# Two stacked masked graph-attention layers over groups of four graphs

A Trainium2 kernel in raw Bass, and a series of changes to it. Each change is traced through the code, then its result is given.

Layer 0 runs two passes, A and B, over groups of four graphs: each iteration `t` works on pass A of group `t`, pass B of group `t - 1`, the front normalisation of group `t + 1` and the output of group `t - 2`. Sync loads and stores, the tensor engine transposes and multiplies into PSUM banks, scalar and vector empty those banks, and gpsimd builds masks, inverses and low halves. Weights and activations are split into a high and a low part; six weight blocks of layer 0 are staged in working buffers and split by the vector engine at `t == 0`. PSUM banks form rings: `jobs` gives each product a bank and a use number, and a `full` and an `empty` semaphore per bank count those uses. Layer 1 follows with the same kind of pipeline, and inside a layer the order between engines rests on counted semaphore waits.

## The inputs

The reference program's inputs, by name, type and shape:

~~~text
x: float32 [128, 128, 384]
adj: float32 [128, 128, 128]
L0_gnn_W_left: float32 [2, 384, 384]
L0_gnn_W_right: float32 [2, 384, 384]
L0_gnn_W_lin: float32 [2, 384, 384]
L0_gnn_b_lin: float32 [2, 384]
L0_gnn_ln_a: float32 [2, 384]
L0_gnn_ln_b: float32 [2, 384]
L1_gnn_W_left: float32 [384, 384]
L1_gnn_b_left: float32 [384]
L1_gnn_W_self: float32 [384, 384]
L1_gnn_b_self: float32 [384]
L1_gnn_W_right: float32 [384, 384]
L1_gnn_b_right: float32 [384]
L1_gnn_gamma: float32 [384]
L1_gnn_beta: float32 [384]
~~~

## The kernel

This version passes the check below. Parts that the changes do not touch are left out, as marked.

~~~python
from contextlib import ExitStack
import concourse.bass as bass
from concourse import mybir
F32 = mybir.dt.float32
F32R = mybir.dt.float32r
ALU = mybir.AluOpType
ACT = mybir.ActivationFunctionType
AX_X = mybir.AxisListType.X
P = 128
G = 4
A, B = 0, 1
def psum_jobs(order, banks, rounds, extra=0):
    return {job: ((extra + m) % banks, rounds + (extra + m) // banks + 1) for m, job in enumerate(order)}
def l0_phase(nc, x, adj, adj_t, w_left, w_right, w_lin_t, b_lin, ln_cols, ln_a1, ln_b1, x2):
    n_graphs, S, H = x.shape
    groups = n_graphs // G
    KC = H // P
    GS = G * S
    HV = H + 2
    LN_EPS = 1e-5
    SIGMA_EPS = 1e-3
    SUM_EPS = 1e-10
    TEMPER = float(H) ** 0.5
    UNBIAS = H / (H - 1.0)
    NUMBERS = (-0.5, 0.5, -1.0, LN_EPS, UNBIAS, SIGMA_EPS)
    RSQRT, SQRT, RECIP, N_LN_EPS, N_UNBIAS, N_SIGMA_EPS = range(6)
    assert S == P and H % P == 0
    with ExitStack() as ctx:
        def sb(name, shape, dt=F32):
            return ctx.enter_context(nc.sbuf_tensor(name, shape, dt))
        def sem(name):
            return ctx.enter_context(nc.semaphore("l0_" + name))
        def sems(name, n=2):
            return [sem(f"{name}{i}") for i in range(n)]
        w_hi = [[sb(f"w_hi{s}{w}", [P, KC, H], F32R) for w in range(3)] for s in (A, B)]
# ... lines 36 to 53 left out
        pt_lo = sb("pt_lo", [P, KC, 2, GS], F32R)
        val = sb("val", [P, G, H])
        val_hi = sb("val_hi", [P, G, HV], F32R)
        val_lo = sb("val_lo", [P, G, HV], F32R)
        um = sb("um", [P, 2, G, S])
        eu = sb("eu", [P, G, S])
        eu_hi = sb("eu_hi", [P, G, S], F32R)
        eu_lo = sb("eu_lo", [P, G, S], F32R)
        c = [sb(f"c{s}", [P, G, HV]) for s in (A, B)]
        rsum = [sb(f"rsum{s}", [P, 2, G]) for s in (A, B)]
        stats = [sb(f"stats{s}", [P, G, 6]) for s in (A, B, 2)]
        mv = [sb(f"mv{s}", [P, G, 2]) for s in (A, B, 2)]
        inv = [sb(f"inv{s}", [P, 4, G]) for s in (A, B, 2)]
        pp = [ctx.enter_context(nc.psum_tensor(f"pp{i}", [P, 512], F32)) for i in range(3)]
        pq = [ctx.enter_context(nc.psum_tensor(f"pq{i}", [P, 512], F32)) for i in range(5)]
        p_full, p_empty = sems("p_full", 3), sems("p_empty", 3)
        q_full, q_empty = sems("q_full", 5), sems("q_empty", 5)
        ident_zero, ident_ready = sem("ident_zero"), sem("ident_ready")
        consts_loaded = sem("consts_loaded")
        consts_set = sem("consts_set")
        w_loaded, w_hi_ready, w_ready = sems("w_loaded"), sem("w_hi_ready"), sem("w_ready")
        x_loaded, xres_loaded, x2_stored = sem("x_loaded"), sem("xres_loaded"), sem("x2_stored")
        adj_loaded = sems("adj_loaded")
        masks_ready = sems("masks_ready")
        z_ready = sems("z_ready")
        ht_lo_ready = sems("ht_lo_ready")
        pt_hi_ready = sems("pt_hi_ready")
        val_hi_ready, val_lo_ready = sems("val_hi_ready"), sems("val_lo_ready")
        scores_summed, exp_ready = sems("scores_summed"), sems("exp_ready")
        e_ready, e_hi_ready, e_lo_ready = sems("e_ready"), sems("e_hi_ready"), sems("e_lo_ready")
        rsum_eps, rsum_ready, c_scaled = sems("rsum_eps"), sems("rsum_ready"), sems("c_scaled")
        bn_ready, mv_ready = sems("bn_ready", 3), sems("mv_ready", 3)
        inv_step, inv_ready = sems("inv_step", 3), sems("inv_ready", 3)
        fin_z, fin_a, fin_b, x2_ready = sem("fin_z"), sem("fin_a"), sem("fin_b"), sem("x2_ready")
        x_g = x.rearrange("(g b) s h -> g s b h", b=G)
        x2_g = x2.rearrange("(g b) s h -> g s b h", b=G)
        adj_g = adj.rearrange("(g b) i j -> g i b j", b=G)
        adj_t_g = adj_t.rearrange("(g b) j i -> g j b i", b=G)
        def jobs(t, a, b, n, f):
            order_p, order_q = [], []
            if a:
                order_p += [("pt", A, j) for j in range(2 * KC)]
            if f:
                order_q += [("ctx", B, i) for i in range(G)]
            if b:
                order_p += [("ht", B, k) for k in range(KC)]
            if a:
                order_q += [("val", A, 0), ("val", A, 1), ("u", A, 0), ("u", A, 1), ("val", A, 2), ("val", A, 3)]
            if b:
                order_p += [("pt", B, j) for j in range(2 * KC)]
            if a:
                order_q += [("ctx", A, i) for i in range(G)]
            if b:
                order_q += [("u", B, 0), ("u", B, 1)] + [("val", B, i) for i in range(G)]
            if n:
                order_p += [("ht", A, k) for k in range(KC)]
            if isinstance(t, int):
                n_a, n_b = min(t, groups) if t > 0 else 0, max(0, min(t - 1, groups))
                n_n, n_f = min(t + 1, groups), max(0, t - 2)
                rounds_q, extra_q = divmod(10 * n_a + 6 * n_b + 4 * n_f, 5)
                return {**psum_jobs(order_p, 3, 2 * n_a + 3 * n_b + n_n),
                        **psum_jobs(order_q, 5, rounds_q, extra_q)}
            return {**psum_jobs(order_p, 3, 6 * t - 2), **psum_jobs(order_q, 5, 4 * t - 3, 1)}
        def bank_of(job, table):
            ring = (pp, p_full, p_empty) if job[0] in ("ht", "pt") else (pq, q_full, q_empty)
            n, use = table[job]
            return ring[0][n], ring[1][n], ring[2][n], use
        def run(engine, iteration):
            def flags(t):
                return 0 <= t < groups, 1 <= t <= groups, -1 <= t < groups - 1, 2 <= t <= groups + 1
            for t in range(-1, 3):
                iteration(t, *flags(t))
            with engine.Fori(3, groups - 1) as t:
                iteration(t, True, True, True, True)
            for t in range(groups - 1, groups + 2):
                iteration(t, *flags(t))
        block = ctx.enter_context(nc.Block())
        @block.sync
        def _(sp):
            def load_x(g):
                sp.dma_start(xin[:], x_g[g]).then_inc(x_loaded, 16)
            def load_adj(s, g):
                sp.dma_start(adj_tr[s][:], adj_t_g[g]).then_inc(adj_loaded[s], 16)
                sp.dma_start(adj_n[s][:], adj_g[g]).then_inc(adj_loaded[s], 16)
            load_x(0)
            sp.dma_start(cols[:], ln_cols).then_inc(consts_loaded, 16)
            sp.dma_start(bias[:], b_lin.partition_broadcast(P)).then_inc(consts_loaded, 16)
            sp.dma_start(a1[:], ln_a1.partition_broadcast(P)).then_inc(consts_loaded, 16)
            sp.dma_start(b1[:], ln_b1.partition_broadcast(P)).then_inc(consts_loaded, 16)
            for n, (s, w) in enumerate((s, w) for s in (A, B) for w in range(3)):
                staging = (val, xres)[n % 2]
                src = (w_left, w_right, w_lin_t)[w][s].rearrange("(k p) n -> p k n", p=P)
                if n >= 2:
                    sp.wait_ge(w_ready, n - 1)
                sp.dma_start(staging[:, 0:KC, :], src).then_inc(w_loaded[n % 2], 16)
            def iteration(t, a, b, n, f):
                at = isinstance(t, int)
                if n and not (at and t < 0):
                    sp.wait_ge(ht_lo_ready[A], KC * (t + 1))
                    load_x(t + 1)
                if a:
                    if not at or t >= 1:
                        sp.wait_ge(e_ready[A], t)
                    load_adj(A, t)
                if b:
                    if not at or t >= 2:
                        sp.wait_ge(e_ready[B], t - 1)
                    load_adj(B, t - 1)
                if f:
                    sp.wait_ge(x2_ready, t - 1)
                    sp.dma_start(x2_g[t - 2], xres[:]).then_inc(x2_stored, 16)
                    sp.wait_ge(x2_stored, 16 * (t - 1))
                if b:
                    if at and t == 1:
                        sp.wait_ge(w_ready, 6)
                    sp.dma_start(xres[:], x_g[t - 1]).then_inc(xres_loaded, 16)
            run(sp, iteration)
        @block.tensor
        def _(pe):
            def open_bank(job, table):
                bank, full, empty, use = bank_of(job, table)
                if not isinstance(use, int) or use > 1:
                    pe.wait_ge(empty, use - 1)
                return bank, full
            def transposes(s, table, src):
                for k in range(KC):
                    bank, full = open_bank(("ht", s, k), table)
                    for i in range(G):
                        mm = pe.transpose(bank[:, i * S:(i + 1) * S], src[:, i, k * P:(k + 1) * P], ident[:])
                    mm.then_inc(full, 1)
# ... lines 184 to 198 left out
            def values(s, graphs, table):
                for i in graphs:
                    bank, full = open_bank(("val", s, i), table)
                    cut = slice(i * S, (i + 1) * S)
                    split_product(bank[:, 0:H], [
                        ((ht_hi[s][:, k, cut], ht_lo[s][:, k, cut]), (w_hi[s][2][:, k, :], w_lo[s][2][:, k, :]))
                        for k in range(KC)]).then_inc(full, 1)
            def scores(s, table):
                for half in range(2):
                    bank, full = open_bank(("u", s, half), table)
                    for i in (2 * half, 2 * half + 1):
                        cut = slice(i * S, (i + 1) * S)
                        at = (i % 2) * 2 * S
                        mm = split_product(bank[:, at:at + 2 * S].rearrange("p (w i) -> p w i", w=2), [
                            ((ht_hi[s][:, k, cut], ht_lo[s][:, k, cut]), (pt_hi[:, k, :, cut], pt_lo[:, k, :, cut]))
                            for k in range(KC)])
                    mm.then_inc(full, 1)
            def context(s, g, table):
                pe.wait_ge(e_lo_ready[s], g + 1)
                for i in range(G):
                    pe.wait_ge(val_lo_ready[s], G * g + i + 1)
                    bank, full = open_bank(("ctx", s, i), table)
                    split_product(bank[:, 0:HV], [
                        ((eu_hi[:, i, :], eu_lo[:, i, :]), (val_hi[:, i, :], val_lo[:, i, :]))]).then_inc(full, 1)
            pe.wait_ge(ident_ready, 1)
            def iteration(t, a, b, n, f):
                table = jobs(t, a, b, n, f)
                if isinstance(t, int) and t == 0:
                    pe.wait_ge(w_ready, 3)
                if isinstance(t, int) and t == 1:
                    pe.wait_ge(w_ready, 6)
                if a:
                    pe.wait_ge(ht_lo_ready[A], KC * (t + 1))
                    project(A, table)
                if f:
                    context(B, t - 2, table)
                if b:
                    pe.wait_ge(z_ready[B], t)
                    transposes(B, table, c[A])
                if a:
                    values(A, (0, 1), table)
                    _, _, empty, use = bank_of(("pt", A, 2 * KC - 1), table)
                    pe.wait_ge(empty, use)
                    scores(A, table)
                    values(A, (2, 3), table)
                if b:
                    pe.wait_ge(ht_lo_ready[B], KC * t)
                    project(B, table)
                if a:
                    context(A, t, table)
                if b:
                    _, _, empty, use = bank_of(("pt", B, 2 * KC - 1), table)
                    pe.wait_ge(empty, use)
                    scores(B, table)
                    values(B, (0,), table)
                if n:
                    pe.wait_ge(z_ready[A], t + 2)
                    transposes(A, table, xin)
                if b:
                    values(B, (1, 2, 3), table)
            run(pe, iteration)
        @block.scalar
        def _(act):
            def turned(s, table):
                for k in range(KC):
# ... lines 264 to 266 left out
                    act.activation(ht_hi[s][:, k, :], bank[:], ACT.Relu, **affine)
                    act.activation(ht[s][:, k, :], bank[:], ACT.Relu, **affine).then_inc(empty, 1)
            def pt_high(s, js, table):
                for j in js:
# ... lines 271 to 273 left out
            def val_high(s, graphs, table):
                for i in graphs:
                    _, _, empty, use = bank_of(("val", s, i), table)
                    act.wait_ge(empty, use)
                    act.copy(val_hi[:, i, 0:H], val[:, i, :]).then_inc(val_hi_ready[s], 1)
            def exponential(s, g):
                act.wait_ge(scores_summed[s], g + 1)
# ... lines 281 to 289 left out
            def context_scale(s, g, table):
# ... lines 291 to 293 left out
                for i in range(G):
                    act.activation(c[s][:, i, 0:H], c[s][:, i, 0:H], ACT.Copy,
                                   scale=rsum[s][:, 1, i:i + 1]).then_inc(c_scaled[s], 1)
            act.wait_ge(consts_loaded, 4 * 16)
            def iteration(t, a, b, n, f):
                table = jobs(t, a, b, n, f)
                if a:
                    pt_high(A, range(2 * KC), table)
                if f:
                    if not isinstance(t, int) or t >= 3:
                        act.wait_ge(x2_ready, t - 2)
                    context_out(B, table)
                if b:
                    turned(B, table)
                if f:
                    context_scale(B, t - 2, table)
                if a:
                    val_high(A, range(G), table)
                    exponential(A, t)
                if b:
                    pt_high(B, range(0, 2), table)
                if a:
                    e_high(A, t)
                if b:
                    pt_high(B, range(2, 2 * KC), table)
                if a:
                    context_out(A, table)
                    context_scale(A, t, table)
                if b:
                    val_high(B, (0,), table)
                if n:
                    turned(A, table)
                if b:
                    exponential(B, t - 1)
                    val_high(B, (1,), table)
                    e_high(B, t - 1)
                    val_high(B, (2, 3), table)
            run(act, iteration)
        @block.vector
        def _(dve):
            def moments(s, g, src, step):
                for i in range(G):
                    if step is not None:
                        dve.wait_ge(step, G * g + i + 1)
                    bn = dve.bn_stats(stats[s][:, i, :], src[:, i, 0:H])
                bn.then_inc(bn_ready[s], 1)
                dve.wait_ge(consts_set, 1)
                dve.wait_ge(bn_ready[s], g + 1)
                for i in range(G):
                    ag = dve.bn_aggr(mv[s][:, i, :], stats[s][:, i, :])
                ag.then_inc(mv_ready[s], 1)
            def centre(s, g, src):
                dve.wait_ge(inv_ready[s], g + 1)
                for i in range(G):
                    z = dve.tensor_scalar(src[:, i, 0:H], src[:, i, 0:H], mv[s][:, i, 0:1],
                                          inv[s][:, 3, i:i + 1], ALU.subtract, ALU.mult)
                return z
            def turned_low(s, table):
                for k in range(KC):
                    _, _, empty, use = bank_of(("ht", s, k), table)
                    dve.wait_ge(empty, use)
                    dve.tensor_tensor(ht_lo[s][:, k, :], ht[s][:, k, :], ht_hi[s][:, k, :].bitcast(F32),
                                      ALU.subtract).then_inc(ht_lo_ready[s], 1)
            def pt_low(s, g, js, table):
                for j in js:
                    bank, _, empty, use = bank_of(("pt", s, j), table)
                    dve.wait_ge(pt_hi_ready[s], 2 * KC * g + j + 1)
                    dve.tensor_tensor(pt_lo[:, j // 2, j % 2, :], bank[:], pt_hi[:, j // 2, j % 2, :].bitcast(F32),
                                      ALU.subtract).then_inc(empty, 1)
            def values_out(s, graphs, table, free, free_count):
                for i in graphs:
                    bank, full, empty, use = bank_of(("val", s, i), table)
                    dve.wait_ge(full, use)
                    if free is not None:
                        dve.wait_ge(free, free_count + i)
                    dve.tensor_tensor(val[:, i, :], bank[:, 0:H], bias[:, s, :], ALU.add).then_inc(empty, 1)
            def masked(s, g, table):
                dve.wait_ge(masks_ready[s], g + 1)
# ... lines 372 to 378 left out
            def e_low(s, g):
                dve.wait_ge(e_hi_ready[s], g + 1)
                dve.tensor_tensor(eu_lo[:], eu[:], eu_hi[:].bitcast(F32), ALU.subtract).then_inc(e_lo_ready[s], 1)
            def inverse_sums(s, g, table):
                _, _, empty, use = bank_of(("ctx", s, G - 1), table)
                dve.wait_ge(empty, use)
                dve.tensor_scalar(rsum[s][:, 0, :], c[s][:, :, H], SUM_EPS, None, ALU.add).then_inc(rsum_eps[s], 1)
                dve.wait_ge(rsum_eps[s], g + 1)
                dve.reciprocal(rsum[s][:, 1, :], rsum[s][:, 0, :]).then_inc(rsum_ready[s], 1)
            for n, number in enumerate(NUMBERS):
                dve.memset(num[:, n, :], number)
            dve.memset(val_hi[:, :, H:H + 1].bitcast(F32), 1.0)
            dve.memset(val_hi[:, :, H + 1:HV].bitcast(F32), 0.0)
            dve.memset(val_lo[:, :, H:HV].bitcast(F32), 0.0).then_inc(consts_set, 1)
            def front(g):
                dve.wait_ge(x_loaded, 16 * (g + 1))
                moments(2, g, xin, None)
            def split_weights(s):
                for w in range(3):
                    n = 3 * s + w
                    staging = (val, xres)[n % 2]
                    dve.wait_ge(w_loaded[n % 2], 16 * (n // 2 + 1))
                    dve.tensor_copy(w_hi[s][w][:], staging[:, 0:KC, :]).then_inc(w_hi_ready, 1)
                    dve.wait_ge(w_hi_ready, n + 1)
                    dve.tensor_tensor(w_lo[s][w][:], staging[:, 0:KC, :], w_hi[s][w][:].bitcast(F32),
                                      ALU.subtract).then_inc(w_ready, 1)
            def iteration(t, a, b, n, f):
                table = jobs(t, a, b, n, f)
                at = isinstance(t, int)
                if at and t == 0:
                    split_weights(A)
                    split_weights(B)
                    dve.wait_ge(consts_loaded, 4 * 16)
                if a:
                    pt_low(A, t, range(0, 2), table)
                if b:
                    centre(A, t - 1, c[A]).then_inc(z_ready[B], 1)
                if a:
                    pt_low(A, t, range(2, 2 * KC), table)
                if f:
                    inverse_sums(B, t - 2, table)
                if b:
                    turned_low(B, table)
                if f:
                    moments(B, t - 2, c[B], c_scaled[B])
                free = (val_lo_ready[B], G * (t - 2) + 1) if not at or t >= 2 else (None, 0)
                if a:
                    values_out(A, (0, 1), table, *free)
                    masked(A, t, table)
                    values_out(A, (2, 3), table, *free)
                if f:
                    centre(B, t - 2, c[B]).then_inc(fin_z, 1)
                if n:
                    front(t + 1)
                if b:
                    pt_low(B, t - 1, range(0, 2), table)
                if a:
                    e_low(A, t)
                if b:
                    pt_low(B, t - 1, range(2, 4), table)
                if n:
                    centre(2, t + 1, xin).then_inc(z_ready[A], 1)
                if b:
                    pt_low(B, t - 1, range(4, 2 * KC), table)
                if a:
                    inverse_sums(A, t, table)
                    moments(A, t, c[A], c_scaled[A])
                free = (val_lo_ready[A], G * t + 1) if not at or t < groups else (val_lo_ready[A], G * (groups - 1) + 1)
                if b:
                    masked(B, t - 1, table)
                    values_out(B, (0,), table, *free)
                if n:
                    turned_low(A, table)
                if b:
                    values_out(B, (1, 2, 3), table, *free)
                    e_low(B, t - 1)
                if f:
                    dve.wait_ge(fin_b, t - 1)
                    dve.wait_ge(xres_loaded, 16 * (t - 1))
                    dve.scalar_tensor_tensor(xres[:], c[B][:, :, 0:H], 0.0, xres[:], ALU.max,
                                             ALU.add).then_inc(x2_ready, 1)
            run(dve, iteration)
        @block.gpsimd
        def _(pool):
# ... lines 463 to 491 left out
            def values_low(s, g, graphs):
                for i in graphs:
                    pool.wait_ge(val_hi_ready[s], G * g + i + 1)
                    pool.tensor_tensor(val_lo[:, i, 0:H], val[:, i, :], val_hi[:, i, 0:H].bitcast(F32),
                                       ALU.subtract).then_inc(val_lo_ready[s], 1)
            def sum_scores(s, g, table):
                _, _, empty, use = bank_of(("u", s, 1), table)
                pool.wait_ge(empty, use)
                pool.tensor_tensor(eu[:], um[:, 0], um[:, 1], ALU.add).then_inc(scores_summed[s], 1)
            def mask_exp(s, g):
                pool.wait_ge(exp_ready[s], g + 1)
                pool.tensor_tensor(eu[:], eu[:], adj_tr[s][:], ALU.mult).then_inc(e_ready[s], 1)
            def end_affine(g):
                pool.wait_ge(fin_z, g + 1)
                pool.tensor_tensor(c[B][:, :, 0:H], c[B][:, :, 0:H], a1[:, None, :].to_broadcast([P, G, H]),
                                   ALU.mult).then_inc(fin_a, 1)
                pool.wait_ge(fin_a, g + 1)
                pool.tensor_tensor(c[B][:, :, 0:H], c[B][:, :, 0:H], b1[:, None, :].to_broadcast([P, G, H]),
                                   ALU.add).then_inc(fin_b, 1)
            pool.wait_ge(consts_loaded, 4 * 16)
            def iteration(t, a, b, n, f):
                table = jobs(t, a, b, n, f)
                if a:
                    masks(A, t)
                if b:
                    masks(B, t - 1)
                if a:
                    values_low(A, t, (0, 1))
                    sum_scores(A, t, table)
                if f:
                    sigma_inverse(B, t - 2)
                if a:
                    values_low(A, t, (2, 3))
                    mask_exp(A, t)
                if n:
                    front_inverse(t + 1)
                if f:
                    end_affine(t - 2)
                if b:
                    sum_scores(B, t - 1, table)
                    values_low(B, t - 1, (0,))
                    mask_exp(B, t - 1)
                    values_low(B, t - 1, (1, 2, 3))
                if a:
                    sigma_inverse(A, t)
            run(pool, iteration)
def l1_phase(nc, x2, adj_t, w_left_t, w_self_t, w_right_t, biases, gamma, beta, out):
    n_graphs, S, H = x2.shape
    groups = n_graphs // G
    KC = H // P
    GS = G * S
    HV = H + 2
    FRONT_EPS = 1e-5
    LN_EPS = 1e-12
    SUM_EPS = 1e-10
    SCALE = 1.0 / float(H) ** 0.5
    NUMBERS = (-0.5, -1.0, FRONT_EPS, LN_EPS)
    RSQRT, NEGATE, N_FRONT_EPS, N_LN_EPS = range(4)
    FRONT, END = 0, 1
    LEFT, RIGHT, SELF = 0, 1, 2
    with ExitStack() as ctx:
        def sb(name, shape, dt=F32):
            return ctx.enter_context(nc.sbuf_tensor("l1_" + name, shape, dt))
        def sem(name):
            return ctx.enter_context(nc.semaphore("l1_" + name))
        def sems(name, n=2):
            return [sem(f"{name}{i}") for i in range(n)]
        w_hi = [sb(f"w_hi{w}", [P, KC, H], F32R) for w in range(3)]
# ... lines 560 to 581 left out
        diag = sb("diag", [P, G])
        et = sb("et", [P, 2, G, S])
        et_hi = sb("et_hi", [P, 2, G, S], F32R)
        et_lo = sb("et_lo", [P, 2, G, S], F32R)
        c = sb("c", [P, G, HV])
        zc = sb("zc", [P, G, H])
        q = sb("q", [P, 4, G])
        stats = [sb(f"stats{n}", [P, G, 6]) for n in (FRONT, END)]
        mv = [sb(f"mv{n}", [P, G, 2]) for n in (FRONT, END)]
        inv = [sb(f"inv{n}", [P, 4, G]) for n in (FRONT, END)]
        pp = [ctx.enter_context(nc.psum_tensor(f"l1_pp{i}", [P, 512], F32)) for i in range(3)]
        pq = [ctx.enter_context(nc.psum_tensor(f"l1_pq{i}", [P, 512], F32)) for i in range(4)]
        p_full, p_empty = sems("p_full", 3), sems("p_empty", 3)
        q_full, q_empty = sems("q_full", 4), sems("q_empty", 4)
        ident_zero, ident_ready = sem("ident_zero"), sem("ident_ready")
        consts_loaded, consts_set = sem("consts_loaded"), sem("consts_set")
        w_loaded, w_hi_ready, w_ready = sems("w_loaded"), sem("w_hi_ready"), sem("w_ready")
        x_loaded, xres_loaded, adj_loaded = sem("x_loaded"), sem("xres_loaded"), sem("adj_loaded")
        masks_ready = sem("masks_ready")
        bn_ready, mv_ready = sems("bn_ready"), sems("mv_ready")
        inv_step, inv_ready = sems("inv_step"), sems("inv_ready")
        z_ready, ht_lo_ready = sems("z_ready"), sem("ht_lo_ready")
        max_ready, bias_ready = sem("max_ready"), sem("bias_ready")
        diag_masked, diag_ready = sem("diag_masked"), sem("diag_ready")
        et_hi_ready, et_lo_ready = sem("et_hi_ready"), sem("et_lo_ready")
        val_hi_ready, val_lo_ready = sem("val_hi_ready"), sem("val_lo_ready")
        q_ready = sem("q_ready")
        scaled, shifted, out_ready, out_stored = sem("scaled"), sem("shifted"), sem("out_ready"), sem("out_stored")
        x_g = x2.rearrange("(g b) s h -> g s b h", b=G)
        out_g = out.rearrange("(g b) s h -> g s b h", b=G)
        adj_t_g = adj_t.rearrange("(g b) j i -> g j b i", b=G)
        def jobs(t, a, n):
            order_p, order_q = [], []
            if a:
                order_p += [("u", 0), ("et", 0)]
                order_q += [("val", w, i) for w in (LEFT, RIGHT, SELF) for i in range(G)]
            if n:
                order_p += [("ht", k) for k in range(KC)]
            if a:
                order_p += [("ctx", i) for i in range(G)]
            if isinstance(t, int) and t < 0:
                return psum_jobs(order_p, 3, 0)
            return {**psum_jobs(order_p, 3, 3 * t + 1), **psum_jobs(order_q, 4, 3 * t)}
        def bank_of(job, table):
            ring = (pq, q_full, q_empty) if job[0] == "val" else (pp, p_full, p_empty)
            n, use = table[job]
            return ring[0][n], ring[1][n], ring[2][n], use
        def run(engine, iteration):
            iteration(-1, False, True, False, False)
            iteration(0, True, True, False, False)
            iteration(1, True, True, True, False)
            iteration(2, True, True, True, True)
            with engine.Fori(3, groups - 1) as t:
                iteration(t, True, True, True, True)
            iteration(groups - 1, True, False, True, True)
            iteration(groups, False, False, True, True)
            iteration(groups + 1, False, False, False, True)
        block = ctx.enter_context(nc.Block())
        @block.sync
        def _(sp):
            sp.dma_start(xin[:], x_g[0]).then_inc(x_loaded, 16)
            sp.dma_start(bias[:], biases.partition_broadcast(P)).then_inc(consts_loaded, 16)
            sp.dma_start(gam[:], gamma.partition_broadcast(P)).then_inc(consts_loaded, 16)
            sp.dma_start(bet[:], beta.partition_broadcast(P)).then_inc(consts_loaded, 16)
            for w, src in enumerate((w_left_t, w_right_t, w_self_t)):
                if w == 2:
                    sp.wait_ge(w_ready, 1)
                sp.dma_start((val[0], val[1])[w % 2][:, 0:KC, :],
                             src.rearrange("(k p) n -> p k n", p=P)).then_inc(w_loaded[w % 2], 16)
            def iteration(t, a, n, f, e_):
                if n and not (isinstance(t, int) and t < 0):
                    sp.wait_ge(ht_lo_ready, KC * (t + 1))
                    sp.dma_start(xin[:], x_g[t + 1]).then_inc(x_loaded, 16)
                if a:
                    if not isinstance(t, int) or t >= 1:
                        sp.wait_ge(masks_ready, t)
                    sp.dma_start(adj_tr[:], adj_t_g[t]).then_inc(adj_loaded, 16)
                if e_:
                    sp.wait_ge(out_ready, t - 1)
                    sp.dma_start(out_g[t - 2], xres[:]).then_inc(out_stored, 16)
                    sp.wait_ge(out_stored, 16 * (t - 1))
                if f:
                    sp.dma_start(xres[:], x_g[t - 1]).then_inc(xres_loaded, 16)
            run(sp, iteration)
        @block.tensor
        def _(pe):
            def open_bank(job, table):
                bank, full, empty, use = bank_of(job, table)
                if not isinstance(use, int) or use > 1:
                    pe.wait_ge(empty, use - 1)
                return bank, full
# ... lines 673 to 686 left out
            def values(w, table):
                for i in range(G):
                    bank, full = open_bank(("val", w, i), table)
                    cut = slice(i * S, (i + 1) * S)
                    split_product(bank[:, 0:H], [
                        ((ht_hi[:, k, cut], ht_lo[:, k, cut]), (w_hi[w][:, k, :], w_lo[w][:, k, :]))
                        for k in range(KC)]).then_inc(full, 1)
            pe.wait_ge(ident_ready, 1)
            def iteration(t, a, n, f, e_):
                table = jobs(t, a, n)
                if a:
                    pe.wait_ge(ht_lo_ready, KC * (t + 1))
                    scores(table)
                    if isinstance(t, int) and t == 0:
                        pe.wait_ge(w_ready, 3)
                    values(LEFT, table)
                    bank, full = open_bank(("et", 0), table)
                    _, _, scores_empty, use = bank_of(("u", 0), table)
                    pe.wait_ge(scores_empty, use)
                    for i in range(G):
                        mm = pe.transpose(bank[:, i * S:(i + 1) * S], e[:, i, :], ident[:])
                    mm.then_inc(full, 1)
                    values(RIGHT, table)
                    values(SELF, table)
                if n:
                    pe.wait_ge(z_ready[FRONT], t + 2)
                    for k in range(KC):
                        bank, full = open_bank(("ht", k), table)
                        for i in range(G):
                            mm = pe.transpose(bank[:, i * S:(i + 1) * S], xin[:, i, k * P:(k + 1) * P], ident[:])
                        mm.then_inc(full, 1)
                if a:
                    pe.wait_ge(et_lo_ready, t + 1)
                    pe.wait_ge(val_lo_ready, 2 * G * (t + 1))
                    for i in range(G):
                        bank, full = open_bank(("ctx", i), table)
                        split_product(bank[:, 0:HV], [
                            ((et_hi[:, w, i, :], et_lo[:, w, i, :]), (val_hi[w][:, i, :], val_lo[w][:, i, :]))
                            for w in (LEFT, RIGHT)]).then_inc(full, 1)
            run(pe, iteration)
        @block.scalar
        def _(act):
            def values_high(w, t, table):
                for i in range(G):
                    _, _, empty, use = bank_of(("val", w, i), table)
                    act.wait_ge(empty, use)
                    act.copy(val_hi[w][:, i, 0:H], val[w][:, i, :]).then_inc(val_hi_ready, 1)
            def centre(n, g, buf, z_buf):
                act.wait_ge(inv_ready[n], g + 1)
                for i in range(G):
                    z = act.activation(z_buf[:, i, 0:H], buf[:, i, 0:H], ACT.Identity, scale=inv[n][:, 3, i:i + 1],
                                       bias=inv[n][:, 2, i:i + 1])
                z.then_inc(z_ready[n], 1)
            def iteration(t, a, n, f, e_):
                table = jobs(t, a, n)
                if a:
                    bank, full, empty, use = bank_of(("u", 0), table)
                    act.wait_ge(bias_ready, t + 1)
                    for i in range(G):
                        ex = act.activation(e[:, i, :], bank[:, i * S:(i + 1) * S], ACT.Exp, scale=SCALE,
                                            bias=neg_max[:, 1, i:i + 1], accum_out=z_sum[:, i:i + 1])
                    ex.then_inc(empty, 1)
                    values_high(LEFT, t, table)
                if f:
                    if not isinstance(t, int) or t >= 2:
                        act.wait_ge(out_ready, t - 1)
                    centre(END, t - 1, c, zc)
                if a:
                    _, _, empty, use = bank_of(("et", 0), table)
                    act.wait_ge(empty, use)
                    act.copy(et_hi[:], et[:]).then_inc(et_hi_ready, 1)
                    values_high(RIGHT, t, table)
                if n:
                    centre(FRONT, t + 1, xin, xin)
                    for k in range(KC):
                        bank, full, empty, use = bank_of(("ht", k), table)
                        act.wait_ge(full, use)
                        act.activation(ht_hi[:, k, :], bank[:], ACT.Relu)
                        act.activation(ht[:, k, :], bank[:], ACT.Relu).then_inc(empty, 1)
            run(act, iteration)
        @block.vector
        def _(dve):
            def moments(n, g, src):
                for i in range(G):
                    bn = dve.bn_stats(stats[n][:, i, :], src[:, i, 0:H])
                bn.then_inc(bn_ready[n], 1)
                dve.wait_ge(consts_set, 1)
                dve.wait_ge(bn_ready[n], g + 1)
                for i in range(G):
                    ag = dve.bn_aggr(mv[n][:, i, :], stats[n][:, i, :])
                ag.then_inc(mv_ready[n], 1)
            def values_out(w, t, table):
                for i in range(G):
# ... lines 780 to 783 left out
                    else:
                        dve.tensor_tensor(val[w][:, i, :], bank[:, 0:H], bias[:, w, :], ALU.add).then_inc(empty, 1)
            for n, number in enumerate(NUMBERS):
                dve.memset(num[:, n, :], number)
# ... lines 788 to 793 left out
            def iteration(t, a, n, f, e_):
                table = jobs(t, a, n)
                if isinstance(t, int) and t == 0:
                    for w in range(3):
                        staging = val[w % 2]
                        dve.wait_ge(w_loaded[w % 2], 16 * (w // 2 + 1))
                        dve.tensor_copy(w_hi[w][:], staging[:, 0:KC, :]).then_inc(w_hi_ready, 1)
                        dve.wait_ge(w_hi_ready, w + 1)
                        dve.tensor_tensor(w_lo[w][:], staging[:, 0:KC, :], w_hi[w][:].bitcast(F32),
                                          ALU.subtract).then_inc(w_ready, 1)
                    dve.wait_ge(consts_loaded, 3 * 16)
                if a:
                    bank, full, _, use = bank_of(("u", 0), table)
# ... lines 807 to 811 left out
                if e_:
                    dve.wait_ge(shifted, t - 1)
                    dve.wait_ge(xres_loaded, 16 * (t - 1))
                    dve.scalar_tensor_tensor(xres[:], zc[:], 0.0, xres[:], ALU.max, ALU.add).then_inc(out_ready, 1)
                if f:
                    moments(END, t - 1, c)
# ... lines 818 to 822 left out
                if a:
# ... lines 824 to 827 left out
                    dve.tensor_tensor(et[:, LEFT], turned, m_lr[:, LEFT], ALU.mult)
                    dve.tensor_tensor(et[:, RIGHT], turned, m_lr[:, RIGHT], ALU.mult).then_inc(empty, 1)
                    dve.wait_ge(diag_masked, t + 1)
                    dve.tensor_reduce(diag[:], e_diag[:], AX_X, ALU.add).then_inc(diag_ready, 1)
                    values_out(RIGHT, t, table)
                    dve.wait_ge(et_hi_ready, t + 1)
                    dve.tensor_tensor(et_lo[:], et[:], et_hi[:].bitcast(F32), ALU.subtract).then_inc(et_lo_ready, 1)
                if a:
                    values_out(SELF, t, table)
# ... lines 837 to 858 left out
        def _(pool):
# ... lines 860 to 864 left out
            pool.wait_ge(consts_set, 1)
            pool.wait_ge(consts_loaded, 3 * 16)
            def inverse(n, step0):
                pool.tensor_tensor(inv[n][:, 3, :], inv[n][:, 0, :], num[:, RSQRT, :], ALU.pow).then_inc(inv_step[n], 1)
# ... lines 869 to 893 left out
            def iteration(t, a, n, f, e_):
                table = jobs(t, a, n)
                if a:
                    pool.wait_ge(adj_loaded, 16 * (t + 1))
                    pool.tensor_tensor(m_self[:], adj_tr[:], ident[:, None, :].to_broadcast([P, G, S]), ALU.mult)
                    for w, sign in ((LEFT, 1), (RIGHT, -1)):
                        sel = pool.affine_select(out=m_lr[:, w], in_=adj_tr[:], compare_op=ALU.is_gt, fill=0.0,
                                                 base=0, pattern=[[0, G], [-sign, S]], channel_multiplier=sign)
                    sel.then_inc(masks_ready, 1)
                if f:
                    end_inverse(t - 1)
                if a:
                    _, _, empty, use = bank_of(("u", 0), table)
                    pool.wait_ge(empty, use)
                    pool.wait_ge(masks_ready, t + 1)
                    pool.tensor_tensor(e_diag[:], e[:], m_self[:], ALU.mult).then_inc(diag_masked, 1)
                    values_low(LEFT, t)
                if n:
                    front_inverse(t + 1)
                if a:
                    values_low(RIGHT, t)
                if f:
                    pool.wait_ge(z_ready[END], t)
                    pool.tensor_tensor(zc[:], zc[:], gam[:, None, :].to_broadcast([P, G, H]),
                                       ALU.mult).then_inc(scaled, 1)
                    pool.wait_ge(scaled, t)
                    pool.tensor_tensor(zc[:], zc[:], bet[:, None, :].to_broadcast([P, G, H]),
                                       ALU.add).then_inc(shifted, 1)
            run(pool, iteration)
def build(nc, x, adj, adj_t, l0_w_left, l0_w_right, l0_w_lin_t, l0_b_lin, l0_ln_cols, l0_ln_a1, l0_ln_b1,
          l1_w_left_t, l1_w_self_t, l1_w_right_t, l1_biases, l1_gamma, l1_beta, out):
    x2 = nc.dram_tensor("x2_scratch", list(x.shape), F32, kind="Internal").ap()
    l0_phase(nc, x, adj, adj_t, l0_w_left, l0_w_right, l0_w_lin_t, l0_b_lin, l0_ln_cols, l0_ln_a1, l0_ln_b1, x2)
    l1_phase(nc, x2, adj_t, l1_w_left_t, l1_w_self_t, l1_w_right_t, l1_biases, l1_gamma, l1_beta, out)
def kernel(**inputs):
# ... lines 929 to 953 left out
    for name, a in laid.items():
        a = np.ascontiguousarray(a)
        arrays[f"in_{name}"] = a
        args.append(nc.dram_tensor(f"in_{name}", a.shape, mybir.dt.from_np(a.dtype), kind="ExternalInput").ap())
    args.append(nc.dram_tensor("out_0", i["x"].shape, mybir.dt.from_np(i["x"].dtype), kind="ExternalOutput").ap())
# ... lines 959 to 962 left out
~~~

## The check

Each version is built for the chip and then run in the instruction-level simulator with its race detector on. The run must end, and the outputs must be finite and agree with the reference within bounds. A version can fail by a data race (a PSUM bank conflict among them), a semaphore race, a deadlock, NaN or inf, wrong values, a read of memory that it has not written, or a refusal by the build. The simulator fills memory that was never written with NaN and refuses most reads of bytes that still belong to an earlier tile.

## Change 1, to the kernel above

~~~diff
--- before.py
+++ after.py
@@ -64,6 +64,7 @@
         stats = [sb(f"stats{s}", [P, G, 6]) for s in (A, B, 2)]
         mv = [sb(f"mv{s}", [P, G, 2]) for s in (A, B, 2)]
         inv = [sb(f"inv{s}", [P, 4, G]) for s in (A, B, 2)]
+        staging = [b[:, 0:KC, 0:H] for b in (val, xres, c[A], c[B], ht[B])]
         pp = [ctx.enter_context(nc.psum_tensor(f"pp{i}", [P, 512], F32)) for i in range(3)]
         pq = [ctx.enter_context(nc.psum_tensor(f"pq{i}", [P, 512], F32)) for i in range(5)]
         p_full, p_empty = sems("p_full", 3), sems("p_empty", 3)
@@ -71,7 +72,7 @@
         ident_zero, ident_ready = sem("ident_zero"), sem("ident_ready")
         consts_loaded = sem("consts_loaded")
         consts_set = sem("consts_set")
-        w_loaded, w_hi_ready, w_ready = sems("w_loaded"), sem("w_hi_ready"), sem("w_ready")
+        w_loaded, w_hi_ready, w_ready = sems("w_loaded", 6), sem("w_hi_ready"), sem("w_ready")
         x_loaded, xres_loaded, x2_stored = sem("x_loaded"), sem("xres_loaded"), sem("x2_stored")
         adj_loaded = sems("adj_loaded")
         masks_ready = sems("masks_ready")
@@ -136,16 +137,15 @@
                 sp.dma_start(adj_tr[s][:], adj_t_g[g]).then_inc(adj_loaded[s], 16)
                 sp.dma_start(adj_n[s][:], adj_g[g]).then_inc(adj_loaded[s], 16)
             load_x(0)
+            for n, (s, w) in enumerate((s, w) for s in (A, B) for w in range(3)):
+                src = (w_left, w_right, w_lin_t)[w][s].rearrange("(k p) n -> p k n", p=P)
+                if n == 5:
+                    sp.wait_ge(w_ready, 1)
+                sp.dma_start(staging[n % 5], src).then_inc(w_loaded[n], 16)
             sp.dma_start(cols[:], ln_cols).then_inc(consts_loaded, 16)
             sp.dma_start(bias[:], b_lin.partition_broadcast(P)).then_inc(consts_loaded, 16)
             sp.dma_start(a1[:], ln_a1.partition_broadcast(P)).then_inc(consts_loaded, 16)
             sp.dma_start(b1[:], ln_b1.partition_broadcast(P)).then_inc(consts_loaded, 16)
-            for n, (s, w) in enumerate((s, w) for s in (A, B) for w in range(3)):
-                staging = (val, xres)[n % 2]
-                src = (w_left, w_right, w_lin_t)[w][s].rearrange("(k p) n -> p k n", p=P)
-                if n >= 2:
-                    sp.wait_ge(w_ready, n - 1)
-                sp.dma_start(staging[:, 0:KC, :], src).then_inc(w_loaded[n % 2], 16)
             def iteration(t, a, b, n, f):
                 at = isinstance(t, int)
                 if n and not (at and t < 0):
@@ -224,7 +224,7 @@
             def iteration(t, a, b, n, f):
                 table = jobs(t, a, b, n, f)
                 if isinstance(t, int) and t == 0:
-                    pe.wait_ge(w_ready, 3)
+                    pe.wait_ge(w_ready, 2)
                 if isinstance(t, int) and t == 1:
                     pe.wait_ge(w_ready, 6)
                 if a:
@@ -236,6 +236,8 @@
                     pe.wait_ge(z_ready[B], t)
                     transposes(B, table, c[A])
                 if a:
+                    if isinstance(t, int) and t == 0:
+                        pe.wait_ge(w_ready, 3)
                     values(A, (0, 1), table)
                     _, _, empty, use = bank_of(("pt", A, 2 * KC - 1), table)
                     pe.wait_ge(empty, use)
@@ -396,11 +398,10 @@
             def split_weights(s):
                 for w in range(3):
                     n = 3 * s + w
-                    staging = (val, xres)[n % 2]
-                    dve.wait_ge(w_loaded[n % 2], 16 * (n // 2 + 1))
-                    dve.tensor_copy(w_hi[s][w][:], staging[:, 0:KC, :]).then_inc(w_hi_ready, 1)
+                    dve.wait_ge(w_loaded[n], 16)
+                    dve.tensor_copy(w_hi[s][w][:], staging[n % 5]).then_inc(w_hi_ready, 1)
                     dve.wait_ge(w_hi_ready, n + 1)
-                    dve.tensor_tensor(w_lo[s][w][:], staging[:, 0:KC, :], w_hi[s][w][:].bitcast(F32),
+                    dve.tensor_tensor(w_lo[s][w][:], staging[n % 5], w_hi[s][w][:].bitcast(F32),
                                       ALU.subtract).then_inc(w_ready, 1)
             def iteration(t, a, b, n, f):
                 table = jobs(t, a, b, n, f)
@@ -435,11 +436,9 @@
                 if a:
                     e_low(A, t)
                 if b:
-                    pt_low(B, t - 1, range(2, 4), table)
+                    pt_low(B, t - 1, range(2, 2 * KC), table)
                 if n:
                     centre(2, t + 1, xin).then_inc(z_ready[A], 1)
-                if b:
-                    pt_low(B, t - 1, range(4, 2 * KC), table)
                 if a:
                     inverse_sums(A, t, table)
                     moments(A, t, c[A], c_scaled[A])
~~~

The change stages the six layer-0 weight blocks through five buffers, issues their loads before the constants, splits the tensor engine's first weight wait, and merges two `pt_low(B, ...)` calls. Two things are to be checked: whether every wait on `consts_loaded` can be met given where sync waits on `w_ready`, and whether `project(A, table)` reads only weights that `w_ready` at 2 covers.

Sync's program puts the six weight loads ahead of the constants. Slot `staging[5 % 5]` is `val` again, so at `n == 5` sync stops at `sp.wait_ge(w_ready, 1)`, and the four loads that bring `consts_loaded` to 64 stand behind it. `w_ready` is raised in `split_weights`, which the vector engine calls at `t == 0`. Its iteration -1 comes first: `centre(2, t + 1, xin)` waits for `inv_ready[2]` at 1, and then `turned_low(A, table)` waits for the `empty` increments of scalar's `turned(A, table)`. Gpsimd's `front_inverse(t + 1)` and scalar's `turned` both follow a `consts_loaded, 4 * 16` wait placed ahead of `run`.

The circle is closed. Sync waits for vector to split block 0, vector waits in `centre` for the inverse, and gpsimd and scalar wait for constants that sync has not issued; `consts_loaded` stays at 0.

`project(A, table)` is never reached: in iteration -1 the tensor engine waits for `z_ready[A]` at 1, which that same `centre` raises. The kernel deadlocks.

Verdict: it deadlocks.

Result: the version deadlocked.

~~~text
DeadlockException: Deadlock detected!
simulate(): machine quiescent with 41 timeline(s) still parked — deadlock:
  core 0 I-162: parked on DeviceAcquire { device: Engine { engine: PE, component: WAIT_STAGE }, role: OTHER, parts: DeviceParts { mask: 65535, mode: 0 } }
  core 0 I-162: parked on SemWait { wait: SyncWait { sync_type: semaphore, id: 135, ant_name: Some("l0_z_ready0"), wait_mode: sem_ge_imm, wait_value: Some(1), wait_reg: None }, receive_overhead_ns: 29 }
  core 0 I-163: parked on DeviceAcquire { device: Engine { engine: PE, component: WAIT_STAGE }, role: OTHER, parts: DeviceParts { mask: 65535, mode: 0 } }
  core 0 I-164: parked on DeviceAcquire { device: Engine { engine: PE, component: WAIT_STAGE }, role: OTHER, parts: DeviceParts { mask: 65535, mode: 0 } }
[cut]
~~~

## Change 2, to the kernel above

~~~diff
--- before.py
+++ after.py
@@ -64,6 +64,7 @@
         stats = [sb(f"stats{s}", [P, G, 6]) for s in (A, B, 2)]
         mv = [sb(f"mv{s}", [P, G, 2]) for s in (A, B, 2)]
         inv = [sb(f"inv{s}", [P, 4, G]) for s in (A, B, 2)]
+        staging = [b[:, 0:KC, 0:H] for b in (val, c[A], xres, ht[B], c[B], xres)]
         pp = [ctx.enter_context(nc.psum_tensor(f"pp{i}", [P, 512], F32)) for i in range(3)]
         pq = [ctx.enter_context(nc.psum_tensor(f"pq{i}", [P, 512], F32)) for i in range(5)]
         p_full, p_empty = sems("p_full", 3), sems("p_empty", 3)
@@ -71,7 +72,7 @@
         ident_zero, ident_ready = sem("ident_zero"), sem("ident_ready")
         consts_loaded = sem("consts_loaded")
         consts_set = sem("consts_set")
-        w_loaded, w_hi_ready, w_ready = sems("w_loaded"), sem("w_hi_ready"), sem("w_ready")
+        w_loaded, w_hi_ready, w_ready = sems("w_loaded", 6), sem("w_hi_ready"), sem("w_ready")
         x_loaded, xres_loaded, x2_stored = sem("x_loaded"), sem("xres_loaded"), sem("x2_stored")
         adj_loaded = sems("adj_loaded")
         masks_ready = sems("masks_ready")
@@ -135,17 +136,18 @@
             def load_adj(s, g):
                 sp.dma_start(adj_tr[s][:], adj_t_g[g]).then_inc(adj_loaded[s], 16)
                 sp.dma_start(adj_n[s][:], adj_g[g]).then_inc(adj_loaded[s], 16)
+            def load_weights(s, w):
+                src = (w_left, w_right, w_lin_t)[w][s].rearrange("(k p) n -> p k n", p=P)
+                sp.dma_start(staging[3 * s + w], src).then_inc(w_loaded[3 * s + w], 16)
             load_x(0)
+            for w in range(3):
+                load_weights(A, w)
             sp.dma_start(cols[:], ln_cols).then_inc(consts_loaded, 16)
             sp.dma_start(bias[:], b_lin.partition_broadcast(P)).then_inc(consts_loaded, 16)
             sp.dma_start(a1[:], ln_a1.partition_broadcast(P)).then_inc(consts_loaded, 16)
             sp.dma_start(b1[:], ln_b1.partition_broadcast(P)).then_inc(consts_loaded, 16)
-            for n, (s, w) in enumerate((s, w) for s in (A, B) for w in range(3)):
-                staging = (val, xres)[n % 2]
-                src = (w_left, w_right, w_lin_t)[w][s].rearrange("(k p) n -> p k n", p=P)
-                if n >= 2:
-                    sp.wait_ge(w_ready, n - 1)
-                sp.dma_start(staging[:, 0:KC, :], src).then_inc(w_loaded[n % 2], 16)
+            load_weights(B, 0)
+            load_weights(B, 1)
             def iteration(t, a, b, n, f):
                 at = isinstance(t, int)
                 if n and not (at and t < 0):
@@ -155,6 +157,9 @@
                     if not at or t >= 1:
                         sp.wait_ge(e_ready[A], t)
                     load_adj(A, t)
+                    if at and t == 0:
+                        sp.wait_ge(w_ready, 3)
+                        load_weights(B, 2)
                 if b:
                     if not at or t >= 2:
                         sp.wait_ge(e_ready[B], t - 1)
@@ -224,7 +229,7 @@
             def iteration(t, a, b, n, f):
                 table = jobs(t, a, b, n, f)
                 if isinstance(t, int) and t == 0:
-                    pe.wait_ge(w_ready, 3)
+                    pe.wait_ge(w_ready, 2)
                 if isinstance(t, int) and t == 1:
                     pe.wait_ge(w_ready, 6)
                 if a:
@@ -236,6 +241,8 @@
                     pe.wait_ge(z_ready[B], t)
                     transposes(B, table, c[A])
                 if a:
+                    if isinstance(t, int) and t == 0:
+                        pe.wait_ge(w_ready, 3)
                     values(A, (0, 1), table)
                     _, _, empty, use = bank_of(("pt", A, 2 * KC - 1), table)
                     pe.wait_ge(empty, use)
@@ -396,11 +403,10 @@
             def split_weights(s):
                 for w in range(3):
                     n = 3 * s + w
-                    staging = (val, xres)[n % 2]
-                    dve.wait_ge(w_loaded[n % 2], 16 * (n // 2 + 1))
-                    dve.tensor_copy(w_hi[s][w][:], staging[:, 0:KC, :]).then_inc(w_hi_ready, 1)
+                    dve.wait_ge(w_loaded[n], 16)
+                    dve.tensor_copy(w_hi[s][w][:], staging[n]).then_inc(w_hi_ready, 1)
                     dve.wait_ge(w_hi_ready, n + 1)
-                    dve.tensor_tensor(w_lo[s][w][:], staging[:, 0:KC, :], w_hi[s][w][:].bitcast(F32),
+                    dve.tensor_tensor(w_lo[s][w][:], staging[n], w_hi[s][w][:].bitcast(F32),
                                       ALU.subtract).then_inc(w_ready, 1)
             def iteration(t, a, b, n, f):
                 table = jobs(t, a, b, n, f)
~~~

The change stages each layer-0 weight block in its own slot of `staging`, with `xres` used twice, moves the last load into iteration 0, and splits the tensor engine's first weight wait. Two things are to be checked: whether `xres` is fully read before `load_weights(B, 2)` overwrites it, and whether `c[A]`, `c[B]` and `ht[B]` get their first results only after `split_weights` has read them.

`xres` is both `staging[2]` and `staging[5]`. Vector reads block 2 in `tensor_copy`, waits for that copy through `w_hi_ready`, and reads it again in the `tensor_tensor` whose increment takes `w_ready` to 3. Sync issues `load_weights(B, 2)` behind `sp.wait_ge(w_ready, 3)`, so both reads are over. That wait can be met: blocks 0 to 2 and the constants are loaded without any wait, and `ht_lo_ready[A]` at 3, which sync needs before it, comes from vector's iteration -1. The residual load into `xres` at `t == 1` waits for `w_ready` at 6.

`c[A]` holds block 1. At `t == 0` the tensor engine passes `pe.wait_ge(w_ready, 3)` before `values(A, (0, 1), table)`; `values_out` waits for those banks, scalar's `val_high` waits for the `empty` it raises, and `context_out(A, table)` follows on scalar. `ht[B]` and `c[B]` hold blocks 3 and 4. `turned(B, table)` copies banks filled by `transposes(B, table, c[A])` at `t == 1`, behind `pe.wait_ge(w_ready, 6)`, and `context_out(B, table)` starts at `t == 2`. `val` holds block 0, and `values_out` writes it later on the same engine, from banks that the tensor engine fills behind its wait for `w_ready` at 3. `values`, the printed reader of `w_hi[A][2]`, stands behind that wait too. Every block is read before its buffer is reused.

Verdict: it passes the check.

Result: the version passed the check.

## Change 3, on top of change 2

~~~diff
--- before.py
+++ after.py
@@ -441,11 +441,9 @@
                 if a:
                     e_low(A, t)
                 if b:
-                    pt_low(B, t - 1, range(2, 4), table)
+                    pt_low(B, t - 1, range(3, 2 * KC), table)
                 if n:
                     centre(2, t + 1, xin).then_inc(z_ready[A], 1)
-                if b:
-                    pt_low(B, t - 1, range(4, 2 * KC), table)
                 if a:
                     inverse_sums(A, t, table)
                     moments(A, t, c[A], c_scaled[A])
@@ -514,7 +512,6 @@
                 pool.wait_ge(fin_a, g + 1)
                 pool.tensor_tensor(c[B][:, :, 0:H], c[B][:, :, 0:H], b1[:, None, :].to_broadcast([P, G, H]),
                                    ALU.add).then_inc(fin_b, 1)
-            pool.wait_ge(consts_loaded, 4 * 16)
             def iteration(t, a, b, n, f):
                 table = jobs(t, a, b, n, f)
                 if a:
@@ -595,10 +592,12 @@
         stats = [sb(f"stats{n}", [P, G, 6]) for n in (FRONT, END)]
         mv = [sb(f"mv{n}", [P, G, 2]) for n in (FRONT, END)]
         inv = [sb(f"inv{n}", [P, 4, G]) for n in (FRONT, END)]
-        pp = [ctx.enter_context(nc.psum_tensor(f"l1_pp{i}", [P, 512], F32)) for i in range(3)]
-        pq = [ctx.enter_context(nc.psum_tensor(f"l1_pq{i}", [P, 512], F32)) for i in range(4)]
-        p_full, p_empty = sems("p_full", 3), sems("p_empty", 3)
-        q_full, q_empty = sems("q_full", 4), sems("q_empty", 4)
+        ps = [ctx.enter_context(nc.psum_tensor("l1_ps", [P, 512], F32))]
+        pp = [ctx.enter_context(nc.psum_tensor(f"l1_pp{i}", [P, 512], F32)) for i in range(KC)]
+        pq = [ctx.enter_context(nc.psum_tensor(f"l1_pq{i}", [P, 512], F32)) for i in range(G)]
+        s_full, s_empty = sems("s_full", 1), sems("s_empty", 1)
+        p_full, p_empty = sems("p_full", KC), sems("p_empty", KC)
+        q_full, q_empty = sems("q_full", G), sems("q_empty", G)
         ident_zero, ident_ready = sem("ident_zero"), sem("ident_ready")
         consts_loaded, consts_set = sem("consts_loaded"), sem("consts_set")
         w_loaded, w_hi_ready, w_ready = sems("w_loaded"), sem("w_hi_ready"), sem("w_ready")
@@ -617,19 +616,21 @@
         out_g = out.rearrange("(g b) s h -> g s b h", b=G)
         adj_t_g = adj_t.rearrange("(g b) j i -> g j b i", b=G)
         def jobs(t, a, n):
-            order_p, order_q = [], []
+            table = {}
+            if n:
+                table |= psum_jobs([("ht", k) for k in range(KC)], KC, t + 1)
             if a:
-                order_p += [("u", 0), ("et", 0)]
-                order_q += [("val", w, i) for w in (LEFT, RIGHT, SELF) for i in range(G)]
-            if n:
-                order_p += [("ht", k) for k in range(KC)]
-            if a:
-                order_p += [("ctx", i) for i in range(G)]
-            if isinstance(t, int) and t < 0:
-                return psum_jobs(order_p, 3, 0)
-            return {**psum_jobs(order_p, 3, 3 * t + 1), **psum_jobs(order_q, 4, 3 * t)}
+                table |= psum_jobs([("u", 0), ("et", 0)], 1, 2 * t)
+                table |= psum_jobs([("val", w, i) for w in (LEFT, RIGHT, SELF) for i in range(G)] +
+                                   [("ctx", i) for i in range(G)], G, 4 * t)
+            return table
         def bank_of(job, table):
-            ring = (pq, q_full, q_empty) if job[0] == "val" else (pp, p_full, p_empty)
+            if job[0] in ("u", "et"):
+                ring = (ps, s_full, s_empty)
+            elif job[0] == "ht":
+                ring = (pp, p_full, p_empty)
+            else:
+                ring = (pq, q_full, q_empty)
             n, use = table[job]
             return ring[0][n], ring[1][n], ring[2][n], use
         def run(engine, iteration):
@@ -707,8 +708,6 @@
                         pe.wait_ge(w_ready, 3)
                     values(LEFT, table)
                     bank, full = open_bank(("et", 0), table)
-                    _, _, scores_empty, use = bank_of(("u", 0), table)
-                    pe.wait_ge(scores_empty, use)
                     for i in range(G):
                         mm = pe.transpose(bank[:, i * S:(i + 1) * S], e[:, i, :], ident[:])
                     mm.then_inc(full, 1)
~~~

The change replaces two `pt_low(B, ...)` calls with one, drops gpsimd's layer-0 `consts_loaded` wait, and regroups layer 1's PSUM banks into three rings. Two things are to be checked: whether opening `("et", 0)` in `ps` waits until all of `e` is written, and whether the `pt_low(B, ...)` calls together cover every `j`, giving each `p_empty` the counts its waiters expect.

Ring `ps` has one bank: in iteration `t`, `("u", 0)` is use 2t + 1 and `("et", 0)` use 2t + 2. `open_bank` for the second waits for `s_empty[0]` at 2t + 1, raised by `ex.then_inc(empty, 1)` on the last of the four activations that write `e`. The Trainium skill's PSUM page states that ScalarE's queue is strict FIFO, and the removed wait would, under the new table, ask for this same count, so this place holds.

The `pt_low(B, ...)` calls take `range(0, 2)` and `range(3, 2 * KC)`, which is 0, 1, 3, 4, 5. Pass B first runs at `t == 1`. Each bank of `pp` has then had 4 uses; six A tiles add 2 and `("ht", B, k)` adds 1, so `p_empty[2]` is 7. Tile 2 is use 8 of bank 2 and is never released; tile 5 is use 9, and opening it needs 8.

Tensor waits there, scalar waits for `p_full[2]` at 9, and vector at `j = 5` waits for `pt_hi_ready[B]` at 6: a deadlock. `pt_lo[:, 1, 0, :]` also keeps pass A's part, but its reader `scores(B, table)` comes later.

Verdict: it deadlocks.

Result: the version deadlocked.

~~~text
DeadlockException: Deadlock detected!
simulate(): machine quiescent with 51 timeline(s) still parked — deadlock:
  core 0 I-2086: parked on SemWait { wait: SyncWait { sync_type: semaphore, id: 102, ant_name: Some("l0_p_full2"), wait_mode: sem_ge_imm, wait_value: Some(9), wait_reg: None }, receive_overhead_ns: 8 }
  core 0 I-2088: parked on DeviceAcquire { device: Engine { engine: Activation, component: WAIT_STAGE }, role: OTHER, parts: DeviceParts { mask: 65535, mode: 0 } }
  core 0 I-2090: parked on DeviceAcquire { device: Engine { engine: Activation, component: WAIT_STAGE }, role: OTHER, parts: DeviceParts { mask: 65535, mode: 0 } }
  core 0 I-2092: parked on DeviceAcquire { device: Engine { engine: Activation, component: WAIT_STAGE }, role: OTHER, parts: DeviceParts { mask: 65535, mode: 0 } }
[cut]
~~~

## Change 4, on top of change 2

~~~diff
--- before.py
+++ after.py
@@ -404,9 +404,9 @@
                 for w in range(3):
                     n = 3 * s + w
                     dve.wait_ge(w_loaded[n], 16)
-                    dve.tensor_copy(w_hi[s][w][:], staging[n]).then_inc(w_hi_ready, 1)
+                    dve.tensor_copy(w_hi[s][w][:], staging[n % 5]).then_inc(w_hi_ready, 1)
                     dve.wait_ge(w_hi_ready, n + 1)
-                    dve.tensor_tensor(w_lo[s][w][:], staging[n], w_hi[s][w][:].bitcast(F32),
+                    dve.tensor_tensor(w_lo[s][w][:], staging[n % 5], w_hi[s][w][:].bitcast(F32),
                                       ALU.subtract).then_inc(w_ready, 1)
             def iteration(t, a, b, n, f):
                 table = jobs(t, a, b, n, f)
@@ -441,11 +441,9 @@
                 if a:
                     e_low(A, t)
                 if b:
-                    pt_low(B, t - 1, range(2, 4), table)
+                    pt_low(B, t - 1, range(2, 2 * KC), table)
                 if n:
                     centre(2, t + 1, xin).then_inc(z_ready[A], 1)
-                if b:
-                    pt_low(B, t - 1, range(4, 2 * KC), table)
                 if a:
                     inverse_sums(A, t, table)
                     moments(A, t, c[A], c_scaled[A])
~~~

The change makes `split_weights` index `staging` by `n % 5` and merges the last two `pt_low(B, ...)` calls into one ahead of `centre(2, t + 1, xin)`. Two things are to be checked: whether `split_weights` reads, for each `n`, the buffer that `load_weights` filled for `w_loaded[n]`, and whether the merged `pt_low` can finish without anything that follows from `z_ready[A]`.

`load_weights` fills `staging[3 * s + w]`, which is `staging[n]`, and raises `w_loaded[n]`. Blocks 0 to 4 go to `val`, `c[A]`, `xres`, `ht[B]` and `c[B]`; block 5, `w_lin_t[1]`, goes to `xres`. `split_weights` reads `staging[n % 5]`, which is the same buffer for `n` from 0 to 4. At `n = 5` it waits for `w_loaded[5]` and then reads `staging[0]`, which is `val`. That buffer still holds block 0, `w_left[0]`, because `values_out(A, (0, 1), table, *free)` follows later on the same engine. The bytes are loaded and finite, and `w_ready` still reaches 6, so nothing stalls. `w_hi[B][2]` and `w_lo[B][2]` become the split of `w_left[0]`.

The merged `pt_low` waits for `pt_hi_ready[B]`; scalar's `pt_high(B, ...)` precedes `turned(A, table)`, and `project(B, table)` precedes the tensor engine's `z_ready[A]` wait, so that place holds.

`values(B, ...)` multiplies every group by `w_hi[B][2]` and `w_lo[B][2]`. The wrong products pass through `val` and the context into `c[B]`, `x2` and layer 1, so the output has wrong values.

Verdict: it gives wrong values.

Result: the version gave wrong values.

~~~text
output 0 (128, 128, 384): relative error 6.639e-01 (under 2e-2 is asked for); farthest at (49, 73, 143): -0.3159456253051758 for 5.474067211151123
~~~
